# A change to a kernel

A Trainium2 kernel in raw Bass. Each change is traced through the code before it is run; then its result is given, and at the end why.

## The inputs

From the reference program:

~~~python
kernel_name = 'mk_macaron_d1_jaxref_r4_01ad4f'
~~~

The reference program's inputs, by name, type and shape:

~~~text
L0_attn_hidden_states: float32 [2, 2048, 256]
L0_attn_Wq: float32 [512, 256]
L0_attn_bq: float32 [512]
L0_attn_Wk: float32 [512, 256]
L0_attn_bk: float32 [512]
L0_attn_Wv: float32 [512, 256]
L0_attn_bv: float32 [512]
L0_attn_Wo: float32 [256, 512]
L0_attn_bo: float32 [256]
L0_ffn_w_gate: float32 [704, 256]
L0_ffn_w_up: float32 [704, 256]
L0_ffn_w_down: float32 [256, 704]
~~~

## The kernel

This version passes the check below. Parts that the changes do not touch are left out, as marked.

~~~python
from contextlib import ExitStack
import numpy as np
import concourse.bass as bass
from concourse import mybir
F32 = mybir.dt.float32
F32R = mybir.dt.float32r
ALU = mybir.AluOpType
ACT = mybir.ActivationFunctionType
AX_X = mybir.AxisListType.X
P = 128
BLOCK = 16
SIX = 6.0
# ... lines 13 to 18 left out
def macaron_kernel(nc, x_in, wq, bq, wk, bk, wv, bv, wo, bo, w_gate, w_up, w_down, out):
    T, D = x_in.shape
    I = w_gate.shape[0]
    E = wq.shape[0]
    B = 2
    S = T // B
    NT = T // P
    NS = S // P
    KD = D // P
    KE = E // P
    G = 2 * I
# ... lines 30 to 33 left out
    HK = I // P
    HR = I - HK * P
    NG = S // 512
    QT = 4
    NQ = NT // QT
    HQ = NQ // B
    CH = NS
# ... lines 41 to 43 left out
    NL = D + 2
    ROOT = float(np.sqrt(D))
    SCALE = 1.0 / float(np.sqrt(D))
    LEAD = 4
# ... lines 48 to 51 left out
    with ctx:
        def sb(name, shape, dt=F32, at=ctx):
            return at.enter_context(nc.sbuf_tensor(name, shape, dt))
# ... lines 55 to 66 left out
        nv = sb("nv", [P, KD, NL + D], F32R)
# ... lines 68 to 72 left out
        nmean = sb("nmean", [P, NT])
# ... lines 74 to 120 left out
        k_hi = sb("k_hi", [P, KD, S], F32R, at=att)
        k_lo = sb("k_lo", [P, KD, S], F32R, at=att)
        q_hi = sb("q_hi", [P, KD, QT * P], F32R, at=att)
        q_lo = sb("q_lo", [P, KD, QT * P], F32R, at=att)
        top = sb("top", [P, QT * P], at=att)
        plain = ExitStack()
        s_ring = sb("s_ring", [P, RING, QT * P], at=plain)
        plain.close()
        sb("slots_ahead_of_xk", [P, RING - 4, QT * P], at=plain)
        xk = sb("xk", [P, NS, D], at=plain)
        plain.close()
        sb("slots_ahead_of_xn", [P, RING - 2, QT * P], at=plain)
# ... lines 133 to 139 stand in the diff
        xv = sb("xv", [P, NS, 2 * D], F32R, at=att)
        m2 = sb("m2", [P, QT], at=att)
        mr = sb("mr", [P, QT], at=att)
# ... lines 143 to 145 left out
        bank5 = ps("bank5", [P, 5, 512])
        bank2 = ps("bank2", [P, 2, 512])
        bank_b = ps("bank_b", [P, 512])
# ... lines 149 to 154 left out
        dn = bank_b[:, 0:D]
# ... lines 156 to 170 left out
        wc = {k: sem("w_" + k) for k in ("amax", "up", "neg", "inv", "y", "y_pool", "abs", "rnd", "grid", "q", "T", "hi",
                                         "sub", "lo")}
        aw = {k: sem("aw_" + k) for k in ("bcast", "bk", "row", "row_s", "woT", "woT_s", "m", "m_hi", "m_sub", "m_lo", "nv", "nv_hi",
# ... lines 174 to 187 left out
        dn_done, down_done, x_new, x_last = sem("dn_done"), sem("down_done"), sem("x_new"), sem("x_last")
# ... lines 189 to 192 left out
        xt_done, xvhi_done, xvlo_done, ones_set = sem("xt_done"), sem("xvhi_done"), sem("xvlo_done"), sem("ones_set")
        last_set, half_done, ahi_done, alo_done = sem("last_set"), sem("half_done"), sem("ahi_done"), sem("alo_done")
        asub_done, proj_done = sem("asub_done"), sem("proj_done")
        q_done, qhi_done, qlo_done, xb_done = sem("q_done"), sem("qhi_done"), sem("qlo_done"), sem("xb_done")
        s_done, evac_done, top_done, topT_done, m_done = (sem("s_done"), sem("evac_done"), sem("top_done"),
# ... lines 198 to 201 left out
        phi_done, plo_done, pv_done, ri_done, x_att = (sem("phi_done"), sem("plo_done"), sem("pv_done"),
                                                       sem("ri_done"), sem("x_att"))
# ... lines 204 to 223 left out
        def product_lowers(f, k):
            whole = sum(by_product(0, j) for j in range(-LEAD, NT)) if f else 0
            return whole + sum(by_product(f, j) for j in range(-LEAD, k + 1))
        def whole(f, k):
# ... lines 228 to 247 left out
        def vector_lowers(f, k):
            whole = sum(by_vector(0, j) for j in range(NT)) if f else 0
            return whole + sum(by_vector(f, j) for j in range(k + 1))
# ... lines 251 to 254 left out
        def yabs_of(f, k, lo, hi):
            return yabs_sb[:, lo:hi] if early(k) or f and (at(k, 0) or at(k, 1)) else yabs[:, lo:hi]
# ... lines 257 to 259 left out
            return (bank5[:, 3:5, :], bank2[:], bank5[:, 2:4, :], bank2[:])[g]
        def query_bank(n, e):
            if e == 0:
                return bank5[:, 0, :]
            return bank2[:, 1, :] if n else bank5[:, 1, :]
        def top_bank(n):
            return bank2[:, 1, :] if n == HQ - 1 else bank5[:, 1, :]
        def keys_input(b, g, a):
            return xn[:, a, :] if b else xk[:, 4 * g + a, :]
        def sums_slot(m):
            if m == HQ - 1:
                return (CH * HQ + 12) % RING
            return (CH * NQ if m >= NQ - 2 else CH * (m + 2) + 2) % RING
        def sums_hi(m, kd):
            return p_lo[:, sums_slot(m) + kd, :]
        def sums_lo(m, kd):
            return p_lo[:, sums_slot(m) + KD + kd, :]
        def out_bank(m, a):
            if m == NQ - 1:
                return (bank_b[:], bank5[:, 3, :], bank5[:, 4, :], bank5[:, 3, :])[a]
            return (bank2[:, 0, :], bank_b[:])[a % 2]
        def score_buf(n, c):
            return s_ring[:, (CH * n + c) % RING, :]
        def lower_buf(n, c):
            return p_lo[:, (CH * n + c) % RING, :]
        def upper_buf(n, c):
# ... lines 286 to 291 stand in the diff
            return isinstance(c, int) and c == value
        def part(c):
            return 0 if hidden(c) else I, Z if ahead(c) else I
        def weight_groups():
            for j in range(0, GT, 4):
                tiles = range(j, min(j + 4, GT))
                cols = slice(j * P, (tiles[-1] + 1) * P)
# ... lines 299 to 353 left out
        def _(pool):
# ... lines 355 to 426 left out
            def value_weights_less_last():
                pool.wait_ge(wv_in, 16)
                nc.gpsimd.tensor_tensor(out=wv_d[:], in0=wv_s[:], in1=wv_s[:, :, D - 1:D].to_broadcast([P, KE, D]),
                                        op=ALU.subtract).then_inc(aw["wv_d"], 1)
# ... lines 431 to 434 left out
            def ffn_step(f):
                def residual(t, par):
                    pool.wait_ge(down_done, (NT - 1) * f + t + 1)
# ... lines 438 to 444 left out
                def scaled_by_pool(k):
                    lo = 0 if whole(f, k) else I
# ... lines 447 to 509 left out
            def p_lower(n, c):
                pool.wait_ge(phi_done, CH * n + c + 1)
                nc.gpsimd.tensor_tensor(out=lower_buf(n, c), in0=score_buf(n, c), in1=upper_buf(n, c).bitcast(F32),
                                        op=ALU.subtract).then_inc(plo_done, 1)
            def add_bias(t):
# ... lines 515 to 520 left out
                nc.gpsimd.tensor_tensor(out=x[:, t, :], in0=x[:, t, :], in1=bias_row[:],
                                        op=ALU.add).then_inc(xb_done, 1)
            def keys_normalised(g):
                pool.wait_ge(o_nmr, NG + g + 1)
                if g:
                    pool.wait_ge(kT_done, NG + g)
                else:
                    pool.wait_ge(pv_done, CH * (HQ - 2) + 12)
                for a in range(4):
                    t = NS + 4 * g + a
# ... lines 531 to 553 stand in the diff
                    if n != HQ and c in (5, 7, 9, 11):
                        add_bias(QT * (n - 1) + (c - 5) // 2)
                    if n == HQ - 1 and c == 14:
                        keys_normalised(0)
                    if n == NQ - 1 and c == 3:
                        inverse_std(n - 3)
                if n == HQ:
                    for a in range(QT):
                        add_bias(QT * (n - 1) + a)
                    for g in range(NG):
                        sum_inputs_normalised(g)
                if n == 1:
                    output_std(NG * B - 1)
                if n == HQ - 1:
                    keys_normalised(1)
                if 3 <= n < NQ - 1:
                    inverse_std(n - 3)
            p_lower(NQ - 1, 0)
# ... lines 572 to 600 left out
        def _(dve):
# ... lines 602 to 638 left out
            def weight_grid(i):
# ... lines 640 to 650 left out
                nc.vector.scalar_tensor_tensor(out=wgrid[:, i % 2, :], in0=wabs_i, scalar=ROUND, in1=wrnd[:],
                                               op0=ALU.max, op1=ALU.subtract).then_inc(wc["grid"], 1)
# ... lines 653 to 666 left out
            def ffn_step(f):
# ... lines 668 to 674 left out
                def scales(k, par):
                    lo, hi = part(k)
# ... lines 677 to 697 left out
                def to_grid(k):
                    lo, hi = part(k)
# ... lines 700 to 709 left out
                    nc.vector.scalar_tensor_tensor(out=grid[:, lo:hi], in0=abs_k, scalar=ROUND,
                                                   in1=rounded[:, lo:hi], op0=ALU.max,
                                                   op1=ALU.subtract).then_inc(grid_done, 1)
                def scaled(k):
                    lo, hi = part(k)
# ... lines 715 to 753 left out
                def lower(k, par):
# ... lines 755 to 759 left out
                    nc.vector.tensor_tensor(out=T_hi[HR:P, par, HK + KD, :], in0=bank[HR:P, HK + KD, :],
                                            in1=T_hi[HR:P, par, HK + KD, :].bitcast(F32),
                                            op=ALU.subtract).then_inc(vector_lo, 1)
                def lower_late(k, par):
                    bank = T_bank(k).rearrange("p a (n t) -> p (a n) t", t=P)
                    dve.wait_ge(late_hi, 2 * f + k - NT + 3)
                    nc.vector.tensor_tensor(out=T_lo[:, par, 0:4, :], in0=bank[:, 0:4, :],
                                            in1=T_hi[:, par, 0:4, :].bitcast(F32),
                                            op=ALU.subtract).then_inc(late_lo, 1)
# ... lines 769 to 771 left out
                    nc.vector.tensor_tensor(out=T_hi[HR:P, par, HK + KD, :], in0=bank[HR:P, HK + KD, :],
                                            in1=T_hi[HR:P, par, HK + KD, :].bitcast(F32),
                                            op=ALU.subtract).then_inc(late_lo, 1)
# ... lines 775 to 824 left out
            def keys_lower(b, g):
                dve.wait_ge(khi_done, b * NG + (g + 1))
                cols = slice(g * 512, (g + 1) * 512)
                nc.vector.tensor_tensor(out=k_lo[:, :, cols], in0=keys_bank(b, g), in1=k_hi[:, :, cols].bitcast(F32),
                                        op=ALU.subtract).then_inc(klo_done, 1)
            def queries_lower(n, e):
                dve.wait_ge(qhi_done, KD * n + e + 1)
# ... lines 832 to 842 stand in the diff
                if kd == 0:
                    dve.wait_ge(pv_done, CH * m + 15)
                nc.vector.tensor_tensor(out=sums_lo(m, kd), in0=sum_bank[:, kd, :],
                                        in1=sums_hi(m, kd).bitcast(F32), op=ALU.subtract).then_inc(alo_done, 1)
# ... lines 847 to 862 stand in the diff
            def shift_of(n):
                r = r_all[:, QT * n:QT * (n + 1)]
                dve.wait_ge(m_done, n + 1)
# ... lines 866 to 870 left out
                nc.vector.tensor_tensor(out=shift[:], in0=mr[:], in1=r, op=ALU.subtract).then_inc(sh_done, 1)
            def shifted(n, c):
                dve.wait_ge(spread_done, n + 1)
                dve.wait_ge(evac_done, CH * n + c + 1)
                p = score_buf(n, c)
                nc.vector.tensor_tensor(out=p, in0=p, in1=shift_bank, op=ALU.subtract).then_inc(diff_done, 1)
            def inverse_sum(n, a):
                dve.wait_ge(proj_done, QT * n + a + 1)
                nc.vector.reciprocal(rinv[:, a:a + 1], out_bank(n, a)[:, D + 1:D + 2]).then_inc(ri_done, 1)
            def new_x(n, a):
                t = QT * n + a
                dve.wait_ge(ri_done, t + 1)
                nc.vector.scalar_tensor_tensor(out=x[:, t, :], in0=out_bank(n, a)[:, 0:D], scalar=rinv[:, a:a + 1],
                                               in1=x[:, t, :], op0=ALU.mult, op1=ALU.add).then_inc(x_att, 1)
            def finish(n, *which):
                if which[0] == 0:
                    if n:
                        dve.wait_ge(x_att, QT * n)
                    dve.wait_ge(xb_done, QT * (n + 1))
                inverse_sum(n, which[0])
                for a in which[1:]:
# ... lines 892 to 897 stand in the diff
                for a in range(2 if g == NG - 1 else 4):
                    t = NS + 4 * g + a
                    nc.vector.tensor_scalar(out=xn[:, a, :], in0=x[:, t, :], scalar1=nmean[:, t:t + 1],
# ... lines 901 to 909 left out
            dve.wait_ge(x_new, NT - 1)
            dve.wait_ge(aw["rows_s"], 2)
# ... lines 912 to 920 stand in the diff
                    maximum(n - 1)
                    shift_of(n - 1)
# ... lines 923 to 931 left out
                    finish(n - 2, 0, 1)
# ... lines 933 to 936 left out
                    finish(n - 2, 2, 3)
# ... lines 938 to 946 left out
                    for c in range(8):
                        running_top(n, c)
                        if c + 12 < CH:
                            shifted(n - 1, c + 12)
                    sums_lower(n - 1, 0)
# ... lines 952 to 965 stand in the diff
                queries_lower(n, 0)
                maximum(n - 1)
                shift_of(n - 1)
# ... lines 969 to 976 stand in the diff
                    sums_lower(n - 2, 0)
                    sums_lower(n - 2, 1)
                    running_top(n, 0)
                    running_top(n, 1)
                    shifted(n - 1, 3)
                    finish(n - 2, 0, 1)
                    shifted(n - 1, 4)
                    finish(n - 2, 2, 3)
                    ahead_by, done = 3, 2
                for c in range(done, CH):
                    running_top(n, c)
# ... lines 988 to 1029 left out
            to_grid(0)
            scaled(1)
            second_product(2)
# ... lines 1033 to 1040 stand in the diff
        def _(act):
            act.wait_ge(half_set, 1)
            nc.scalar.activation(warm[:], mhalf[:, 0:1], ACT.Silu)
            act.wait_ge(ident_done, 1)
            nc.scalar.activation(neg_ident[:], ident[:], ACT.Copy, scale=-1.0).then_inc(neg_set, 1)
            nc.scalar.activation(nv[:, KD - 1, D:NL], ident[:, P - 2:P], ACT.Copy).then_inc(last_set, 1)
            def upper_group(n):
                _, hi_dst, lo_dst, _ = groups[n]
                act.wait_ge(wc["T"], n + 1)
                nc.scalar.activation(hi_dst, group_bank(n, hi_dst), ACT.Copy).then_inc(wc["hi"], 1)
            def lower_group(n):
                _, hi_dst, lo_dst, _ = groups[n]
                act.wait_ge(wc["sub"], n + 1)
                nc.scalar.activation(lo_dst, group_bank(n, hi_dst), ACT.Copy).then_inc(wc["lo"], 1)
# ... lines 1055 to 1097 left out
            def nv_upper():
                act.wait_ge(aw["nv"], KD)
# ... lines 1100 to 1143 left out
            def keys_upper(b, g):
                act.wait_ge(kT_done, b * NG + (g + 1))
                if b:
                    act.wait_ge(s_done, CH * HQ)
# ... lines 1148 to 1153 left out
            def keys_normalised_rest():
                act.wait_ge(o_nmr, 2 * NG)
                act.wait_ge(kT_done, 2 * NG - 1)
# ... lines 1157 to 1160 left out
            def sums_upper(m, kd):
                if kd == 0:
                    act.wait_ge(half_done, m + 1)
                    act.wait_ge(pv_done, CH * m + 14)
                else:
                    act.wait_ge(pv_done, CH * (m + 1))
                if m == NQ - 1:
                    act.wait_ge(proj_done, QT * m)
                nc.scalar.activation(sums_hi(m, kd), sum_bank[:, kd, :], ACT.Copy).then_inc(ahi_done, 1)
            def sums_rest(m, kd):
                act.wait_ge(asub_done, kd + 1)
                nc.scalar.activation(sums_lo(m, kd), sum_bank[:, kd, :], ACT.Copy).then_inc(alo_done, 1)
            def new_statistics(t):
                act.wait_ge(x_att, t + 1 if t < NT - QT else NT)
                statistics(t, NT + t)
            def ffn_step(f):
                def absolute(k):
                    lo, hi = part(k)
                    if last(k):
                        act.wait_ge(y_done, scaled_apart(f, k))
                        nc.scalar.activation(silu[:], z[:, lo:hi], ACT.Abs, scale=ROUND).then_inc(abs_done, 1)
# ... lines 1182 to 1185 left out
                    if f and at(k, 2):
                        act.wait_ge(x_att, NT)
                    if f == 0 and at(k, 0):
                        act.wait_ge(aw["row_s"], 1)
                    nc.scalar.activation(yabs_of(f, k, lo, hi), y[:, lo:hi], ACT.Abs, scale=ROUND).then_inc(abs_done, 1)
                def down_out(t, par):
# ... lines 1192 to 1194 left out
                    nc.scalar.activation(down[:, par, :], dn, ACT.Copy, scale=0.5).then_inc(down_done, 1)
# ... lines 1196 to 1347 left out
            def queries_upper(n):
                if n:
                    act.wait_ge(s_done, CH * n)
                for e in range(KD):
                    act.wait_ge(q_done, KD * n + e + 1)
                    nc.scalar.activation(q_hi[:, e, :], query_bank(n, e), ACT.Identity, bias=bqk[:, e:e + 1],
                                         scale=1.0).then_inc(qhi_done, 1)
            def sum_inputs_upper(b, g):
# ... lines 1356 to 1362 stand in the diff
                nc.scalar.activation(xv[:, 4 * g:4 * g + 4, 0:D - 1], of[:, :, 0:D - 1], ACT.Copy).then_inc(xvhi_done, 1)
            def evacuate(n, c):
                g = CH * n + c
                act.wait_ge(s_done, g + 1)
                if g >= RING:
                    act.wait_ge(pv_done, g - RING + 1)
                if n == HQ and c < 2:
                    act.wait_ge(kT_done, B * NG)
                if n % HQ != 1 and n >= 2 and c == 2:
                    act.wait_ge(proj_done, QT * (n - 1))
                if n == HQ and c == 12:
                    act.wait_ge(proj_done, QT * n)
                if n == HQ + 1 and c == 0:
                    act.wait_ge(xvlo_done, 2 * NG)
                nc.scalar.activation(score_buf(n, c), score_bank(c), ACT.Copy).then_inc(evac_done, 1)
            def exponential(n, c):
                act.wait_ge(diff_done, CH * n + c + 1)
                p = score_buf(n, c)
                nc.scalar.activation(p, p, ACT.Exp, scale=SCALE).then_inc(exp_done, 1)
            def p_upper(n, c):
                g = CH * n + c
                act.wait_ge(exp_done, g + 1)
                if g >= PR:
                    act.wait_ge(pv_done, g - PR + 1)
                else:
                    act.wait_ge(kT_done, NG)
                    act.wait_ge(xvlo_done, NG)
                nc.scalar.activation(upper_buf(n, c), score_buf(n, c), ACT.Copy).then_inc(phi_done, 1)
# ... lines 1391 to 1393 left out
            for edge, value in ((D, 1.0), (2 * D, 0.0)):
                nc.scalar.activation(xv[:, :, edge - 1:edge], mhalf[:, 0:NS].unsqueeze(2), ACT.Copy,
# ... lines 1396 to 1411 left out
            for n in range(1, NQ):
                if n == HQ:
# ... lines 1414 to 1431 left out
                    exponential(n - 1, 7)
                    p_upper(n - 1, 7)
                    keys_upper(1, 3)
                    for c in range(8, 10):
                        exponential(n - 1, c)
                        p_upper(n - 1, c)
                    for c in range(8):
                        if c + 10 < CH:
                            exponential(n - 1, c + 10)
                            p_upper(n - 1, c + 10)
                        evacuate(n, c)
                        if c in (3, 6):
                            new_statistics(QT * (n - 2) + c // 3 - 1)
                    sums_upper(n - 1, 0)
                    sums_upper(n - 1, 1)
                    evacuate(n, 8)
                    sum_inputs_upper(1, 0)
# ... lines 1449 to 1466 stand in the diff
                    exponential(n - 1, 1)
                    evacuate(n, 0)
                    sums_upper(n - 2, 0)
                    sums_upper(n - 2, 1)
                    p_upper(n - 1, 1)
                    evacuate(n, 1)
                for c in range(0 if n % HQ == 1 else 2, CH):
                    if n == NQ - 1 and c >= 9:
                        evacuate(n, c)
# ... lines 1476 to 1488 stand in the diff
            normalise(0)
            p_upper(n - 1, CH - 1)
            exponential(n, 0)
            absolute(-4)
            p_upper(n, 0)
            normalise(1)
            sums_upper(n - 1, 0)
            exponential(n, 1)
            sums_upper(n - 1, 1)
            p_upper(n, 1)
            for c in range(2, 4):
                exponential(n, c)
                p_upper(n, c)
# ... lines 1502 to 1538 left out
        def _(pe):
            def transpose(dst, src):
                return nc.tensor.transpose(dst, src, ident[:])
            def transpose_to(dst, src, first):
                return nc.tensor.matmul(dst, lhsT=src, rhs=ident[:], is_transpose=True, start=first, stop=True,
                                        skip_group_check=True)
# ... lines 1545 to 1558 left out
            def key_query_lower():
                pe.wait_ge(aw["m_hi"], 1)
                nc.tensor.matmul(m_bank, lhsT=neg_ident[:], rhs=m_hi[:].rearrange("p a d -> p (a d)"), start=False,
                                 stop=True, skip_group_check=True).then_inc(aw["m_sub"], 1)
# ... lines 1563 to 1569 left out
            def query_bias():
# ... lines 1571 to 1573 left out
                for n, col in enumerate(cols):
                    last = nc.tensor.matmul(bq_sum[:, n:n + 1], lhsT=col, rhs=one, start=n == 0, stop=True,
                                            skip_group_check=True)
# ... lines 1577 to 1584 left out
            def value_output_product(dt):
# ... lines 1586 to 1588 left out
                product(nv_bank[:, dt * D:(dt + 1) * D], wv_d[:, :, dt * P:(dt + 1) * P], woT,
                        dt == 0).then_inc(aw["nv"], 1)
            def value_output_lower():
                pe.wait_ge(aw["nv_hi"], 1)
                nc.tensor.matmul(nv_bank.rearrange("p (a d) -> p a d", d=D), lhsT=neg_ident[:], rhs=nv[:, :, 0:D],
                                 start=False, stop=True, skip_group_check=True).then_inc(aw["nv_sub"], 1)
# ... lines 1595 to 1599 left out
            def weight_lower(n):
                _, hi_dst, _, _ = groups[n]
                pe.wait_ge(wc["hi"], n + 1)
                nc.tensor.matmul(group_bank(n, hi_dst), lhsT=neg_ident[:], rhs=hi_dst, start=False, stop=True,
                                 skip_group_check=True).then_inc(wc["sub"], 1)
# ... lines 1605 to 1607 left out
            def transpose_group(n):
                srcs, hi_dst, _, pieces = groups[n]
                pe.wait_ge(wc["q"], pieces)
                if n < G1:
                    if n >= 3:
                        pe.wait_ge(wc["lo"], n - 2)
# ... lines 1614 to 1617 left out
                elif n == G1 + 2:
                    pe.wait_ge(wc["lo"], n - 1)
# ... lines 1620 to 1626 left out
            def gate_up(par, part):
                lo, hi = ((0, 512), (512, 1024), (1024, G))[part]
                terms = [(T, kd, w) for kd in range(KD)
# ... lines 1630 to 1637 left out
            def project_down_first(par, dn):
                terms = [(k, half) for k in range(HK) for half in (0, D)]
# ... lines 1640 to 1642 left out
            def project_down_rest(par, dn):
                terms = [(T_hi, HK + KD, HK, half) for half in (0, D)] + [(T_lo, k, k, 0) for k in range(HK)]
# ... lines 1645 to 1658 left out
            def chain_lower(f, c, par):
                pe.wait_ge(hi_done, number(f, c))
                if hidden(c):
                    for bank in range(2):
                        last = nc.tensor.matmul(bank2[:, bank, :], lhsT=neg_ident[:],
                                                rhs=T_hi[:, par, 4 * bank:4 * bank + 4, :],
                                                start=False, stop=True, skip_group_check=True)
                else:
                    last = nc.tensor.matmul(bank2[:, 1, P:3 * P], lhsT=neg_ident[:],
                                            rhs=T_hi[:, par, HK:HK + KD, :],
                                            start=False, stop=True, skip_group_check=True)
                last.then_inc(sub_done, 1)
            def sums_subtracted(m, kd):
                pe.wait_ge(ahi_done, KD * m + kd + 1)
# ... lines 1673 to 1696 stand in the diff
                else:
                    pe.wait_ge(lo_done, product_lowers(f, k))
            def ffn_step(f):
                def step(c, par):
# ... lines 1701 to 1713 left out
                    if extra and c == 0:
                        transpose_group(G1 + 2)
                        pe.wait_ge(wc["lo"], G1 + 2)
                    if f and c == 0:
                        for kd in range(KD):
                            sums_subtracted(NQ - 1, kd)
                        pe.wait_ge(x_att, NT - QT)
# ... lines 1721 to 1732 left out
                    if f and c == 0:
                        project(NQ - 1, 0, 1, 2)
# ... lines 1735 to 1742 left out
                        weight_lower(G1 + 1)
                    if gated and c >= 0:
                        gate_up(1 - par, 2)
                    if hidden(c):
                        if f and c == 0:
                            project(NQ - 1, 3)
                        if f or c:
                            pe.wait_ge(down_done, (NT - 1) * f + c)
                        else:
                            pe.wait_ge(wc["lo"], len(groups))
                        pe.wait_ge(hi_done, number(f, c))
                        project_down_first(par, dn)
# ... lines 1755 to 1766 left out
                def down_late(par, dn):
                    pe.wait_ge(late_hi, 2 * f + par + 1)
                    if par == 0:
                        pe.wait_ge(down_done, (NT - 1) * f + NT - 2)
# ... lines 1771 to 1776 left out
                def down_late_rest(par, dn):
                    terms = [(T_lo, k, k, 0) for k in range(HK)] + [(T_hi, HK + KD, HK, half) for half in (0, D)]
# ... lines 1779 to 1824 left out
            pe.wait_ge(wc["lo"], G1)
# ... lines 1826 to 1835 left out
            rounds(0, -2)
            def queries(n, *halves):
                b, g = n // HQ, n % HQ
# ... lines 1839 to 1846 stand in the diff
                terms = [(m, kk, kd) for kd in range(KD)
                         for m, kk in ((m_hi, k_hi), (m_hi, k_lo), (m_lo, k_hi))]
                for e in halves or range(KD):
                    if n == 0 and e == 1:
                        pe.wait_ge(x_last, 1)
                    for i, (m, kk, kd) in enumerate(terms):
# ... lines 1853 to 1878 stand in the diff
            def spread_shift(n):
                pe.wait_ge(sh_done, n + 1)
                if n:
                    pe.wait_ge(diff_done, CH * n)
                else:
                    pe.wait_ge(klo_done, NG)
                for a in range(QT):
                    last = transpose_to(shift_bank[:, a * P:(a + 1) * P],
                                        shift[:, a:a + 1].to_broadcast([P, P]), a == 0)
                last.then_inc(spread_done, 1)
            def weighted_half(n, c, kd, *parts):
                cols = slice(kd * P, (kd + 1) * P)
                for first in parts:
                    of, p = ((cols, upper_buf(n, c)), (slice(D + kd * P, D + (kd + 1) * P), upper_buf(n, c)),
                             (cols, lower_buf(n, c)))[first]
                    last = nc.tensor.matmul(sum_bank[:, kd, :], lhsT=xv[:, c, of], rhs=p,
                                            start=c == 0 and first == 0, stop=c == CH - 1 and first == 2,
                                            skip_group_check=True)
                if 2 in parts:
                    if kd:
                        last.then_inc(pv_done, 1)
                    elif c == CH - 1:
                        last.then_inc(half_done, 1)
            def wait_weighted(n, c):
                pe.wait_ge(phi_done, CH * n + c + 1)
                if n == 0 and c == 0:
                    pe.wait_ge(xvlo_done, NG)
                    pe.wait_ge(ones_set, 2)
                if n == HQ and c % 4 == 0:
                    pe.wait_ge(xvlo_done, NG + c // 4 + 1)
            def weighted_sum(n, c):
                wait_weighted(n, c)
                for kd in range(KD):
                    if c == 0 and n:
                        pe.wait_ge(alo_done, KD * (n - 1) + kd + 1)
# ... lines 1914 to 1932 left out
            scores(0, 0)
            pe.wait_ge(aw["rows_s"], 2)
            transpose_keys(0, 2)
            scores(0, 1)
            pe.wait_ge(klo_done, 2)
            transpose_keys(0, 3)
            for c in range(2, CH):
                scores(0, c)
# ... lines 1941 to 1953 stand in the diff
                            if c == 0:
                                project(n - 2, 2, 3)
                    for c in range(7):
                        scores(n, c)
                        weighted_sum(n - 1, c + 8)
                    scores(n, 7)
                    weighted_last(n - 1)
                    scores(n, 8)
                    project(n - 1, 0, 1)
                    scores(n, 9)
                    project(n - 1, 2, 3)
                    for c in range(10, CH):
                        scores(n, c)
# ... lines 1967 to 1978 stand in the diff
                            summed += 1
                    elif c == 0:
                        weighted_last(n - 2)
                    elif c == 1:
# ... lines 1983 to 1986 left out
                    elif 3 <= c < CH - 1 and c not in alone:
                        weighted_sum(n - 1, summed)
                        summed += 1
                if n == HQ - 1:
                    weighted_sum(n - 1, CH - 4)
                    transpose_top(n)
                    transpose_keys(1, 0)
                    weighted_sum(n - 1, CH - 3)
                    spread_shift(n)
                    weighted_pair(n - 1)
                    queries(n + 1)
                elif n + 1 < NQ:
# ... lines 1999 to 2001 left out
                    spread_shift(n)
                    weighted_sum(n - 1, CH - 2)
            n = NQ - 1
# ... lines 2005 to 2008 left out
            spread_shift(n)
# ... lines 2010 to 2015 left out
            chain_lower(1, -4, 0)
            weighted_sum(n, 2)
            project(n - 1, 2, 3)
            weighted_sum(n, 3)
            wait_lowered(1, -4)
            gate_up(0, 0)
            gate_up(0, 1)
            weighted_sum(n, 4)
            weighted_sum(n, 5)
            transpose_chain(1, -3)
# ... lines 2026 to 2028 left out
            pe.wait_ge(diff_done, CH * NQ)
# ... lines 2030 to 2067 left out
~~~

## The check

Each version is built for the chip and then run in the instruction-level simulator with its race detector on. The run must end, and the outputs must be finite and agree with the reference within bounds. A version can fail by a data race, a semaphore race, a deadlock, NaN or inf, wrong values, a read of memory that it has not written, or a refusal by the build. The simulator fills memory that was never written with NaN and refuses most reads of bytes that still belong to an earlier tile.

## Change 1, to the kernel above

~~~diff
--- before.py
+++ after.py
@@ -133,7 +133,7 @@
         xn = sb("xn", [P, 4, D], at=plain)
         plain.close()
         sb("slots_ahead_of_xt", [P, 14, QT * P], at=plain)
-        xt = sb("xt", [P, 8, D], at=plain)
+        xt = sb("xt", [P, 12, D], at=plain)
         plain.close()
         p_lo = sb("p_lo", [P, RING, QT * P], F32R, at=att)
         p_hi = sb("p_hi", [P, PR, QT * P], F32R, at=att)
@@ -286,6 +286,10 @@
             return p_hi[:, (CH * n + c) % PR, :]
         def score_bank(c):
             return bank5[:, c % 2, :]
+        def xt_group(g):
+            return xt[:, 4 * (g % 3):4 * (g % 3) + 4, :]
+        def from_ring(n, c):
+            return n == 0 and c < CH - 1 or n == HQ and 8 <= c < CH - 1
         def tops(n, c):
             return (CH - 1) * n + c
         def at(c, value):
@@ -531,23 +535,18 @@
                     nc.gpsimd.tensor_scalar(out=xn[:, a, :], in0=x[:, t, :], scalar1=nmean[:, t:t + 1],
                                             scalar2=rstd[:, t:t + 1], op0=ALU.add,
                                             op1=ALU.mult).then_inc(xk2_done, 1)
-            def sum_inputs_lower(g):
-                pool.wait_ge(xvhi_done, g + 1)
-                t = slice(4 * g, 4 * g + 4)
-                nc.gpsimd.tensor_tensor(out=xv[:, t, D:2 * D - 1], in0=xk[:, t, 0:D - 1],
-                                        in1=xv[:, t, 0:D - 1].bitcast(F32), op=ALU.subtract).then_inc(xvlo_done, 1)
             def sum_inputs_normalised(g):
                 if g < 2:
                     pool.wait_ge(pv_done, CH * (HQ - 1) + 14)
+                elif g == 2:
+                    pool.wait_ge(pv_done, CH * HQ)
                 else:
-                    pool.wait_ge(xvlo_done, NG + g - 1)
+                    pool.wait_ge(xvlo_done, NG + 1)
                 for a in range(4):
                     t = NS + 4 * g + a
-                    nc.gpsimd.tensor_scalar(out=xt[:, 4 * (g % 2) + a, :], in0=x[:, t, :], scalar1=nmean[:, t:t + 1],
+                    nc.gpsimd.tensor_scalar(out=xt_group(g)[:, a, :], in0=x[:, t, :], scalar1=nmean[:, t:t + 1],
                                             scalar2=rstd[:, t:t + 1], op0=ALU.add,
                                             op1=ALU.mult).then_inc(xt_done, 1)
-            for g in range(NG):
-                sum_inputs_lower(g)
             for n in range(1, NQ):
                 for c in range(CH):
                     p_lower(n - 1, c)
@@ -832,11 +831,11 @@
                 nc.vector.scalar_tensor_tensor(out=q_lo[:, e, :], in0=query_bank(n, e), scalar=bqk[:, e:e + 1],
                                                in1=q_hi[:, e, :].bitcast(F32), op0=ALU.add,
                                                op1=ALU.subtract).then_inc(qlo_done, 1)
-            def sum_inputs_lower(g):
-                dve.wait_ge(xvhi_done, NG + g + 1)
+            def sum_inputs_lower(b, g):
+                dve.wait_ge(xvhi_done, NG * b + g + 1)
                 t = slice(4 * g, 4 * g + 4)
-                of = slice(4 * (g % 2), 4 * (g % 2) + 4)
-                nc.vector.tensor_tensor(out=xv[:, t, D:2 * D - 1], in0=xt[:, of, 0:D - 1],
+                of = xt_group(g) if b else xk[:, t, :]
+                nc.vector.tensor_tensor(out=xv[:, t, D:2 * D - 1], in0=of[:, :, 0:D - 1],
                                         in1=xv[:, t, 0:D - 1].bitcast(F32), op=ALU.subtract).then_inc(xvlo_done, 1)
             def sums_lower(m, kd):
                 dve.wait_ge(ahi_done, KD * m + kd + 1)
@@ -847,16 +846,20 @@
             def running_top(n, c):
                 if c == 0:
                     return
-                dve.wait_ge(evac_done, CH * n + c + 1)
+                if from_ring(n, c):
+                    dve.wait_ge(evac_done, CH * n + c + 1)
+                else:
+                    dve.wait_ge(s_done, CH * n + c + 1)
                 if c == 1:
                     if n:
+                        dve.wait_ge(evac_done, CH * n + 1)
                         dve.wait_ge(topT_done, n)
                     other = score_buf(n, 0)
                 else:
                     dve.wait_ge(top_done, tops(n, c) - 1)
                     other = top[:]
-                nc.vector.tensor_tensor(out=top[:], in0=score_bank(c) if n else score_buf(n, c), in1=other,
-                                        op=ALU.max).then_inc(top_done, 1)
+                nc.vector.tensor_tensor(out=top[:], in0=score_buf(n, c) if from_ring(n, c) else score_bank(c),
+                                        in1=other, op=ALU.max).then_inc(top_done, 1)
             def maximum(n):
                 dve.wait_ge(topT_done, n + 1)
                 nc.vector.reduce_max(m2[:], top_bank(n).rearrange("p (a k) -> p a k", k=P), AX_X).then_inc(m_done, 1)
@@ -892,6 +895,17 @@
                     inverse_sum(n, a)
                     new_x(n, a - 1)
                 new_x(n, which[-1])
+            def finish_last(n):
+                dve.wait_ge(x_att, QT * n)
+                dve.wait_ge(xb_done, QT * (n + 1))
+                inverse_sum(n, 0)
+                inverse_sum(n, 1)
+                new_x(n, 1)
+                new_x(n, 0)
+                inverse_sum(n, 2)
+                new_x(n, 2)
+                inverse_sum(n, 3)
+                new_x(n, 3)
             def keys_normalised(g):
                 dve.wait_ge(o_nmr, NG + g + 1)
                 dve.wait_ge(kT_done, NG + g)
@@ -912,9 +926,15 @@
             for t in range(QT):
                 row_term(t)
             row_terms_whole(0)
+            sum_inputs_lower(0, 0)
             keys_lower(0, 2)
+            running_top(0, 1)
             keys_lower(0, 3)
-            for c in range(1, CH):
+            running_top(0, 2)
+            for g in range(1, NG):
+                sum_inputs_lower(0, g)
+                running_top(0, g + 2)
+            for c in range(NG + 2, CH):
                 running_top(0, c)
             for n in range(1, NQ):
                 if n == HQ:
@@ -952,14 +972,15 @@
                     sums_lower(n - 1, 1)
                     running_top(n, 8)
                     finish(n - 1, 0, 1)
+                    sum_inputs_lower(1, 0)
                     running_top(n, 9)
-                    sum_inputs_lower(0)
                     finish(n - 1, 2, 3)
+                    sum_inputs_lower(1, 1)
                     running_top(n, 10)
-                    sum_inputs_lower(1)
+                    sum_inputs_lower(1, 2)
                     running_top(n, 11)
                     running_top(n, 12)
-                    sum_inputs_lower(2)
+                    sum_inputs_lower(1, 3)
                     for c in range(13, CH):
                         running_top(n, c)
                     continue
@@ -969,8 +990,6 @@
                 queries_lower(n, 1)
                 shifted(n - 1, 0)
                 shifted(n - 1, 1)
-                if n == HQ + 1:
-                    sum_inputs_lower(3)
                 ahead_by, done = 2, 0
                 if n % HQ != 1:
                     shifted(n - 1, 2)
@@ -1033,8 +1052,7 @@
             to_grid(1)
             scales(2, 0)
             second_lower(0, 0)
-            finish(n, 0, 1, 2)
-            finish(n, 3)
+            finish_last(n)
             second_product(3)
             ffn_rounds(second_ffn, 1)
         @block.scalar
@@ -1356,7 +1374,7 @@
                 if b:
                     act.wait_ge(xt_done, 4 * (g + 1))
                     act.wait_ge(pv_done, CH * HQ)
-                    of = xt[:, 4 * (g % 2):4 * (g % 2) + 4, :]
+                    of = xt_group(g)
                 else:
                     act.wait_ge(xk_done, 4 * (g + 1))
                     of = xk[:, 4 * g:4 * g + 4, :]
@@ -1449,18 +1467,15 @@
                     evacuate(n, 9)
                     sum_inputs_upper(1, 1)
                     evacuate(n, 10)
-                    new_statistics(QT * (n - 2) + 2)
+                    sum_inputs_upper(1, 2)
                     evacuate(n, 11)
                     evacuate(n, 12)
-                    sum_inputs_upper(1, 2)
+                    sum_inputs_upper(1, 3)
                     evacuate(n, 13)
                     evacuate(n, 14)
                     evacuate(n, 15)
-                    new_statistics(QT * (n - 2) + 3)
                     continue
                 queries_upper(n)
-                if n == HQ + 1:
-                    sum_inputs_upper(1, 3)
                 if n % HQ != 1:
                     exponential(n - 1, 0)
                     p_upper(n - 1, 0)
@@ -1476,13 +1491,19 @@
                         exponential(n - 1, c)
                         if c != 13 and c < CH - 1:
                             p_upper(n - 1, c if c < 13 else c - 1)
+                    elif c < 2:
+                        exponential(n - 1, c)
+                        evacuate(n, c)
+                        p_upper(n - 1, c)
                     else:
                         exponential(n - 1, c)
                         p_upper(n - 1, c)
                         evacuate(n, c)
                     if n == 1 and c in (4, 7):
                         statistics(NT - 2 + (c - 4) // 3, NT - 2 + (c - 4) // 3)
-                    if n >= 2 and c in (4, 7, 10, 13):
+                    if n == HQ + 1 and c >= 4 and c % 2 == 0:
+                        new_statistics(QT * (n - 2) - 2 + (c - 4) // 2)
+                    elif n >= 2 and n != HQ + 1 and c in (4, 7, 10, 13):
                         new_statistics(QT * (n - 2) + (c - 4) // 3)
             n = NQ - 1
             p_upper(n - 1, CH - 2)
@@ -1673,24 +1694,27 @@
                 nc.tensor.matmul(sum_bank[:, kd, :], lhsT=neg_ident[:], rhs=sums_hi(m, kd), start=False, stop=True,
                                  skip_group_check=True).then_inc(asub_done, 1)
             def project(m, *which):
-                pe.wait_ge(ahi_done, KD * (m + 1))
-                pe.wait_ge(alo_done, KD * (m + 1))
                 if m == 0:
                     pe.wait_ge(last_set, 1)
                     pe.wait_ge(down_done, NT - 1)
-                for a in which:
-                    if m == NQ - 1:
-                        pe.wait_ge(x_att, QT * m + (a if a == 3 else 0))
-                    elif m or a >= 2:
-                        pe.wait_ge(x_att, QT * m + a - 1)
-                    q = slice(a * P, (a + 1) * P)
-                    terms = [(sums_hi, 1, 0, NL), (sums_lo, 1, 0, NL), (sums_hi, 1, NL, NL + D),
-                             (sums_hi, 0, 0, D), (sums_lo, 0, 0, D), (sums_hi, 0, NL, NL + D)]
-                    for i, (part, kd, lo, hi) in enumerate(terms):
-                        last = nc.tensor.matmul(out_bank(m, a)[:, 0:hi - lo], lhsT=part(m, kd)[:, q],
-                                                rhs=nv[:, kd, lo:hi], start=i == 0, stop=i == len(terms) - 1,
-                                                skip_group_check=True)
-                    last.then_inc(proj_done, 1)
+                for kd in range(KD):
+                    whole = m == NQ - 1 or kd == KD - 1
+                    pe.wait_ge(ahi_done, KD * (m + 1) if whole else KD * m + kd + 1)
+                    pe.wait_ge(alo_done, KD * (m + 1) if whole else KD * m + kd + 1)
+                    for a in which:
+                        if kd == 0 and m == NQ - 1:
+                            pe.wait_ge(x_att, QT * m + (1 if a == 3 else 0))
+                        elif kd == 0 and (m or a >= 2):
+                            pe.wait_ge(x_att, QT * m + a - 1)
+                        q = slice(a * P, (a + 1) * P)
+                        width = NL if kd == KD - 1 else D
+                        terms = [(sums_hi, 0, width), (sums_hi, NL, NL + D), (sums_lo, 0, width)]
+                        for i, (part, lo, hi) in enumerate(terms):
+                            last = nc.tensor.matmul(out_bank(m, a)[:, 0:hi - lo], lhsT=part(m, kd)[:, q],
+                                                    rhs=nv[:, kd, lo:hi], start=kd == 0 and i == 0,
+                                                    stop=kd == KD - 1 and i == 2, skip_group_check=True)
+                        if kd == KD - 1:
+                            last.then_inc(proj_done, 1)
             def wait_lowered(f, k):
                 if by_vector(f, k):
                     pe.wait_ge(vector_lo, vector_lowers(f, k))
@@ -1839,8 +1863,8 @@
                 pe.wait_ge(klo_done, b * NG + g + 1)
                 if n == HQ:
                     pe.wait_ge(m_done, HQ)
-                elif n == 1:
-                    pe.wait_ge(evac_done, CH - 1)
+                elif n and n % HQ == 1:
+                    pe.wait_ge(evac_done, CH * n - 1)
                 elif n:
                     pe.wait_ge(top_done, tops(n - 1, CH - 2))
                 cols = slice(g * QT * P, (g + 1) * QT * P)
@@ -1853,26 +1877,39 @@
                         last = nc.tensor.matmul(query_bank(n, e), lhsT=m[:, kd, e * P:(e + 1) * P],
                                                 rhs=kk[:, kd, cols], start=i == 0, stop=i == len(terms) - 1)
                     last.then_inc(q_done, 1)
-            def scores(n, c):
-                pe.wait_ge(qlo_done, KD * n + 1 if c == 0 else KD * (n + 1))
+            def scores_half(n, c, kd):
+                if c < 2:
+                    pe.wait_ge(qlo_done, KD * n + kd + 1)
+                t = slice(c * P, (c + 1) * P)
+                for i, (kk, q) in enumerate(((k_hi, q_hi), (k_hi, q_lo), (k_lo, q_hi))):
+                    last = nc.tensor.matmul(score_bank(c), lhsT=kk[:, kd, t], rhs=q[:, kd, :],
+                                            start=kd == 0 and i == 0, stop=kd == KD - 1 and i == 2,
+                                            skip_group_check=True)
+                if kd == KD - 1:
+                    last.then_inc(s_done, 1)
+            def wait_scores(n, c):
                 pe.wait_ge(klo_done, NG + NG if n >= HQ else c // 4 + 1)
                 if c == 1 and n and n != HQ:
                     pe.wait_ge(m_done, n)
                 if c >= 2:
                     pe.wait_ge(evac_done, CH * n + c - 1)
-                if c >= 3 and n:
+                if c >= 3 and not from_ring(n, c - 2):
                     pe.wait_ge(top_done, tops(n, c - 2))
-                t = slice(c * P, (c + 1) * P)
-                terms = [(kk, q, kd) for kd in range(KD)
-                         for kk, q in ((k_hi, q_hi), (k_hi, q_lo), (k_lo, q_hi))]
-                for i, (kk, q, kd) in enumerate(terms):
-                    if c == 0 and i == 3:
-                        pe.wait_ge(qlo_done, KD * (n + 1))
-                    last = nc.tensor.matmul(score_bank(c), lhsT=kk[:, kd, t], rhs=q[:, kd, :],
-                                            start=i == 0, stop=i == len(terms) - 1)
-                last.then_inc(s_done, 1)
+            def scores(n, c):
+                wait_scores(n, c)
+                for kd in range(KD):
+                    scores_half(n, c, kd)
+            def scores_pair(n):
+                wait_scores(n, 0)
+                scores_half(n, 0, 0)
+                spread_shift(n - 1)
+                wait_scores(n, 1)
+                scores_half(n, 1, 0)
+                scores_half(n, 0, 1)
+                scores_half(n, 1, 1)
             def transpose_top(n):
                 pe.wait_ge(top_done, tops(n, CH - 1))
+                pe.wait_ge(evac_done, CH * (n + 1))
                 for a in range(QT):
                     last = transpose_to(top_bank(n)[:, a * P:(a + 1) * P], top[:, a * P:(a + 1) * P], a == 0)
                 last.then_inc(topT_done, 1)
@@ -1941,13 +1978,13 @@
             queries(1, 0)
             transpose_top(0)
             queries(1, 1)
-            spread_shift(0)
             for n in range(1, NQ):
                 if n == HQ:
                     project(n - 2, 0, 1)
                     for g, last_c in ((1, 3), (2, 6), (3, 8)):
                         pe.wait_ge(klo_done, NG + g)
-                        pe.wait_ge(qlo_done, KD * (n + 1))
+                        if g == 1:
+                            pe.wait_ge(qlo_done, KD * n + 1)
                         transpose_keys(1, g)
                         for c in range({1: 0, 2: 3, 3: 6}[g], last_c):
                             weighted_sum(n - 1, c)
@@ -1967,12 +2004,14 @@
                     queries(n + 1, 0)
                     transpose_top(n)
                     queries(n + 1, 1)
-                    spread_shift(n)
                     continue
                 alone = SCORES_ALONE.get(n, ())
                 summed = 0
+                if n % HQ == 1:
+                    scores_pair(n)
                 for c in range(CH):
-                    scores(n, c)
+                    if n % HQ != 1 or c >= 2:
+                        scores(n, c)
                     if n % HQ == 1:
                         if 2 <= c < CH - 1:
                             weighted_sum(n - 1, summed)
~~~

### Trace

1. Diff, in order.
 - `xt` grows from 8 to 12 rows. New helpers `xt_group` and `from_ring`.
 - Pool loses `sum_inputs_lower`; its g=2 and g=3 waits in `sum_inputs_normalised` change.
 - Vector takes `sum_inputs_lower(b, g)`. `running_top` waits on `s_done` and reads the PSUM bank unless `from_ring`. `finish_last` is new. Early and n=4 orders change.
 - ACT: `sum_inputs_upper`, `new_statistics` and the first two `p_upper` calls move.
 - PE: `project` loops kd outside a. `queries` waits change. `scores` is split, with `scores_pair` added. `transpose_top` gains an evac wait.

2. Constants. The indices imply KD=2, D=256, CH=16, NG=4, HQ=4, NQ=8. The wait `n == HQ and c < 2` on `kT_done` guards the `xn` slots: 64 % RING = RING-2 gives RING=22. `p_lo` reuses the bytes of `s_ring`, so the subtraction in `p_lower` is in place.

3. Does the larger `xt` hit live bytes? It now fills slots 14..19 (12·256 = 6·512); `xn` starts at 20. For n=3, slot = (48+c) % 22, so c=10..15 are slots 14..19. Groups 0 and 1 (slots 14-17) wait `pv_done` 62, which covers c up to 13. Group 2 (slots 18, 19) waits 64. Group 3 reuses group 0 and waits `xvlo_done` 5, posted after vector's `(1,0)`, itself behind `xvhi_done` 5. The `sums_slot` of m=3 is 76 % 22 = 10, slots 10-13, below `xt`. Reuse by scores starts at (5,0), slot 14, behind `xvlo_done` 8. No overlap.

4. Does losing the Pool block leave `xk` unguarded? `xk` lies on slots 18..25, reaching into `p_hi`. Vector now posts `xvlo_done`, and `p_upper` for g<PR still waits `xvlo_done` NG. `evacuate(1,2)`, slot 18, follows `p_upper(0,0)` on ACT. Guarded. Could `sum_inputs_lower(0,0)` ahead of `keys_lower(0,2)` block? That depends on ACT's order in left-out lines 1396-1411, so nothing is claimed.

5. n=4 order: ACT runs upper(1,0), evac 9, upper(1,1), evac 10, upper(1,2), evac 11, 12, upper(1,3). Vector runs lower(1,0), top 9, lower(1,1), top 10, lower(1,2), top 11. Each vector wait is on an ACT item ahead of the evac that the next top needs. Pool group 3 needs only lower(1,0). No cycle. Statistics 10..15 move to n=5, c=4..14; `inverse_std(2)` needs tiles up to 11, in time.

6. `project`: start is now the kd=0 term, width 256; kd=1 later writes 258 columns. Columns 256, 257 have clear bits and are overwritten, as the Trainium skill's PSUM page describes. A pair uses different banks. For m=7, a=3 shares `bank5[:, 3]` with a=1 and waits `x_att` 29; `finish_last` runs `new_x(n, 1)` first, so 29 means that a=1 has been read. Correct.

7. `scores_pair(1)`: half (0,0) needs `qlo_done` 3; vector then runs maximum(0) and shift_of(0), which lets `spread_shift(0)` go, then queries_lower(1,1), which frees the second halves. No cycle. The two groups accumulate in different banks.

8. `running_top` no longer waits for the evac. Within the score loop, the next writer of `score_bank(c)` is scores(n, c+2), which waits `evac_done` CH·n+c+1 and, if the top reads PSUM, `top_done` tops(n,c). Both readers are covered. ACT and vector may now read one bank together: for (1,2) both wait only on `s_done` 19. The Trainium skill's PSUM page counts two engines reading one bank and quadrant as a collision; whether the check's detector flags two reads is not shown.

9. What else relied on "top done implies evac done"? `queries` does. For n=2, 3, 6, 7 it still has only `pe.wait_ge(top_done, tops(n - 1, CH - 2))`, and `query_bank(n, 0)` is `bank5[:, 0, :]`, the same as `score_bank(14)`. For n=2 the wait is tops(1,14)=29. Formerly `running_top(1,14)` waited `evac_done` 31, so ACT's read was over. Now it waits `s_done` 31 and top 28; `from_ring(1,14)` is false.

10. Does another PE wait cover evac(1,14)? scores(1,15) waits `evac_done` 16+14=30, which is evac(1,13). `weighted_sum(0,12)` needs `phi_done` 13; even (0,14) needs phi 15, and p_upper(0,14) runs before evacuate(1,14) on ACT. `klo_done` is old. So none of these orders it. The time is real too: after evac(1,13) ACT runs exponential(0,14) and p_upper(0,14) before evac(1,14), while top(1,14) needs only the score.

11. The new `pe.wait_ge(evac_done, CH * (n + 1))` in `transpose_top` would cover it if that call comes before `queries(n+1)`. For n=4 the printed order is queries(5,0), transpose_top(4), but n=5 got its own wait, `evac_done` 79. For n=3 transpose_top(3) comes before queries(4), which also waits m_done 4. For n=1, 2, 5, 6 the order is in left-out lines 1999-2001. The wait on tops CH-2, weaker than the CH-1 in `transpose_top`, is of use only when queries comes first, so that order is more likely.

12. Weighing: slots, the `xv` handover, `project` and `finish_last` close. The leading fault is `queries(2)` writing `bank5[:, 0]` against ACT's evacuate(1,14), with the simultaneous bank reads of step 8 as a second exposure. Both would be reported as a race. A pass needs the hidden order to put `transpose_top` first and the detector to accept two reads. Forecast: data race, moderately likely.

Verdict before the run: it fails with a data race (chance of passing: 40 in 100).

### Result

The version failed with a data race.

~~~text
PsumBankConflict: PSUM bank conflict (core 0): DVE READ(bank5) and the earlier Activation READ(bank5) both use PSUM bank 1, partitions 0-31, and nothing orders them: the earlier instruction is Activation instruction #486 and engine DVE is only synchronized with Activation instructions through #485.
Prior Instruction I-5461 : ACT Activation wait:S[s_done]>=16 out=[dt.float32@s_ring_set+7680:[[11264, 128], [1, 512]]] in=[dt.float32@bank5_set+512:[[2560, 128], [1, 512]], 0, 1, 0] func=ActivationFunctionType.Copy  update:S[evac_done]++1
Current Instruction I-2513 : DVE TensorTensor wait:S[top_done]>=14 out=[dt.float32@top_set:[[512, 128], [1, 512]]] in=[dt.float32@bank5_set+512:[[2560, 128], [1, 512]], dt.float32@top_set:[[512, 128], [1, 512]]] op=AluOpType.max  update:S[top_done]++1
~~~

## Trying a fix

Step 8 named it: `top_done`>=14 is `running_top(0, 15)`, `s_done`>=16 is `evacuate(0, 15)`, both reading bank 1 unordered. Restoring the `evac_done` wait cures step 9 too. Likewise `x_att` 29 leaves `new_x(7, 0)` reading `bank_b` while `project_down_first` writes `dn`; a wait for 31 closes it.

~~~diff
--- before.py
+++ after.py
@@ -847,8 +847,5 @@
                 if c == 0:
                     return
-                if from_ring(n, c):
-                    dve.wait_ge(evac_done, CH * n + c + 1)
-                else:
-                    dve.wait_ge(s_done, CH * n + c + 1)
+                dve.wait_ge(evac_done, CH * n + c + 1)
                 if c == 1:
                     if n:
@@ -1771,4 +1768,5 @@
                         if f and c == 0:
                             project(NQ - 1, 3)
+                            pe.wait_ge(x_att, QT * (NQ - 1) + 3)
                         if f or c:
                             pe.wait_ge(down_done, (NT - 1) * f + c)
~~~

Every PSUM read of `running_top` now follows the ACT read of that bank, and `top_done` again implies the evacuation for `queries`. No cycle appears: each evacuation needs only earlier shifts. Count 31 needs the projections 0, 1 and 2, which PE issued before its new wait. The moved statistics, the split `project` and left-out bank assignments remain the risk, so a pass is likely but not sure. Chance of passing: 74 in 100.

The patched version passed the check.

The run confirms that with every `running_top` behind `evac_done` the check passes; a chip did not run it. This cures the fault but gives up the early bank read on `s_done`. No run tested the `x_att` wait alone: it rests on left-out lines of `project_down_first`, and 30 already covers `new_x(7, 0)`. "each evacuation needs only earlier shifts" is false: `evacuate` also waits `s_done`, `pv_done` and, in places, `proj_done`.

## Why change 1 failed

Two engines that both read one PSUM bank and quadrant still need an order between them. The message applies that rule, and the Trainium skill's PSUM page agrees: a ScalarE read together with a VectorE read there raised PSUM_COLLISION on every measured execute, and such readers mostly got wrong data. A chip whose two streams overlap would be harmed. Before the change, the unconditional `evac_done` wait put each top after the copy.

The trace in hindsight. The forecast of a data race was right, but step 12 led with a pair that no run shows, `queries(2)` against `evacuate(1,14)`. The reported mechanism is step 8's, ranked second; its open doubt about two reads is settled by the message, and (0,15) meets it before (1,2). Step 8's "both wait only on `s_done` 19" is false: vector also waits `top_done` 16, which does not order it against ACT. Step 12's "`finish_last` close" was tested only for `bank5[:, 3]`: `x_att` 29 says nothing of `new_x(7, 0)` reading `bank_b`, which `dn` reuses. That is likely a hazard, but no run reported it. Step 9's path is closed in the patched version: `running_top(1,14)` again waits `evac_done` 31. Step 2's RING of 22 is confirmed by 11264 = 22·512. Step 10's "needs only the score" is too strong: top(1,14) waits `top_done` 28 as well, as step 9 says. Step 11 rested on left-out lines.

To carry over. When a change replaces a wait on one reader's completion by a wait on the producer, check whether the two readers are different engines on one PSUM bank and quadrant: two reads there also need an order.
